# Delaying the turn stage of the fused GNN and FFN pre-norm pipeline by one trip, with the late pairs reordered on three engines

A Trainium2 kernel in raw Bass, reviewed for correctness before it was run.

## The reference

~~~python
import numpy as np
import jax
import jax.numpy as jnp
def _softmax(x, axis=-1):
    return jax.nn.softmax(x, axis=axis)
def _gelu(x):
    return jax.nn.gelu(x, approximate=True)
def _silu(x):
    return jax.nn.silu(x)
def _sigmoid(x):
    return jax.nn.sigmoid(x)
def _layernorm(x, axis=-1, eps=1e-05):
    m = jnp.mean(x, axis=axis, keepdims=True)
    v = jnp.var(x, axis=axis, keepdims=True)
    return (x - m) / jnp.sqrt(v + eps)
def _scatter_add(tgt, idx, src, axis=0):
    return tgt.at[idx].add(src)
def _segment_sum(src, seg, n):
    return jax.ops.segment_sum(src, seg, n)
kernel_name = 'mk_gnn_ffn_d1_gnn_r32_f8c9f7'
def setup_inputs(seed: int=0):
    np.random.seed(seed)
    _w = jnp.asarray
    def _rec_inputs():
        import jax
        import jax.numpy as jnp
        _gk = jax.random.key(seed)
        x = -0.0002117 + 1 * jax.random.normal(jax.random.fold_in(_gk, 1), (3125, 256), jnp.float32)
        src = jax.random.randint(jax.random.fold_in(_gk, 2), (50000,), 0, 3125, jnp.int32)
        dst = jax.random.randint(jax.random.fold_in(_gk, 3), (50000,), 0, 3125, jnp.int32)
        _o = jnp.argsort(dst, stable=True)
        src = src[_o]
        dst = dst[_o]
        edge_weight = jax.random.uniform(jax.random.fold_in(_gk, 12), (50000,), jnp.float32, 0.0, 1)
        return (x, src, dst, edge_weight)
    x, src, dst, edge_weight = _rec_inputs()
    def _L0_gnn_setup():
        import jax, jax.numpy as jnp
        import numpy as np
        N_NODES = 3125
        N_EDGES = 50000
        D_IN = 256
        D_OUT = 256
        key = jax.random.key(seed)
        k1, k2, k3, k4, k5 = jax.random.split(key, 5)
        x = jax.random.normal(k1, (N_NODES, D_IN), dtype=jnp.float32)
        edge_src = jax.random.randint(k2, (N_EDGES,), 0, N_NODES, dtype=jnp.int32)
        edge_dst = jax.random.randint(k3, (N_EDGES,), 0, N_NODES, dtype=jnp.int32)
        edge_val = jax.random.uniform(k4, (N_EDGES,), dtype=jnp.float32)
        stdv = 1.0 / np.sqrt(D_OUT)
        weight = jax.random.uniform(k5, (D_IN, D_OUT), dtype=jnp.float32, minval=-stdv, maxval=stdv)
        return {'x': x, 'edge_src': edge_src, 'edge_dst': edge_dst, 'edge_val': edge_val, 'weight': weight}
    _L0_gnn_all = _L0_gnn_setup()
    _L0_gnn_in = {k: v for k, v in _L0_gnn_all.items() if k in ('weight',)}
    del _L0_gnn_all
    def _L0_ffn_setup():
        import math
        import jax, jax.numpy as jnp
        import numpy as np
        CAPACITY_FACTOR = 1.25
        TOP_K = 2
        LN_EPS = 1e-05
        def _layer_norm(x, gamma, beta):
            mu = jnp.mean(x, axis=-1, keepdims=True)
            var = jnp.var(x, axis=-1, keepdims=True)
            return (x - mu) * jax.lax.rsqrt(var + LN_EPS) * gamma + beta
        key = jax.random.key(seed)
        ks = jax.random.split(key, 4)
        B, S, D, F, E = (8, 128, 256, 512, 8)
        x = jax.random.normal(ks[0], (B, S, D), dtype=jnp.float32)
        Wr = jax.random.normal(ks[1], (D, E), dtype=jnp.float32) / np.sqrt(D)
        br = jnp.zeros((E,), jnp.float32)
        W1 = jax.random.normal(ks[2], (E, D, F), dtype=jnp.float32) / np.sqrt(D)
        b1 = jnp.zeros((E, F), jnp.float32)
        W2 = jax.random.normal(ks[3], (E, F, D), dtype=jnp.float32) / np.sqrt(F)
        b2 = jnp.zeros((E, D), jnp.float32)
        gamma = jnp.ones((D,), jnp.float32)
        beta = jnp.zeros((D,), jnp.float32)
        return {'x': x, 'Wr': Wr, 'br': br, 'W1': W1, 'b1': b1, 'W2': W2, 'b2': b2, 'gamma': gamma, 'beta': beta}
    _L0_ffn_all = _L0_ffn_setup()
    _L0_ffn_in = {k: v for k, v in _L0_ffn_all.items() if k in ('Wr', 'br', 'W1', 'b1', 'W2', 'b2', 'gamma', 'beta')}
    del _L0_ffn_all
    return {'x': x, 'src': src, 'dst': dst, 'edge_weight': edge_weight, 'L0_gnn_weight': _L0_gnn_in['weight'], 'L0_ffn_Wr': _L0_ffn_in['Wr'], 'L0_ffn_br': _L0_ffn_in['br'], 'L0_ffn_W1': _L0_ffn_in['W1'], 'L0_ffn_b1': _L0_ffn_in['b1'], 'L0_ffn_W2': _L0_ffn_in['W2'], 'L0_ffn_b2': _L0_ffn_in['b2'], 'L0_ffn_gamma': _L0_ffn_in['gamma'], 'L0_ffn_beta': _L0_ffn_in['beta']}
def reference(x, src, dst, edge_weight, L0_gnn_weight, L0_ffn_Wr, L0_ffn_br, L0_ffn_W1, L0_ffn_b1, L0_ffn_W2, L0_ffn_b2, L0_ffn_gamma, L0_ffn_beta):
    import jax
    import jax.numpy as jnp
    def _L0_gnn_ref(x, edge_src, edge_dst, edge_val, weight):
        import jax, jax.numpy as jnp
        import numpy as np
        N_NODES = 3125
        N_EDGES = 50000
        D_IN = 256
        D_OUT = 256
        msgs = x[edge_src] * edge_val[:, None]
        agg = jax.ops.segment_sum(msgs, edge_dst, num_segments=x.shape[0])
        return agg @ weight
    def _L0_ffn_ref(x, Wr, br, W1, b1, W2, b2, gamma, beta):
        import math
        import jax, jax.numpy as jnp
        import numpy as np
        CAPACITY_FACTOR = 1.25
        TOP_K = 2
        LN_EPS = 1e-05
        def _layer_norm(x, gamma, beta):
            mu = jnp.mean(x, axis=-1, keepdims=True)
            var = jnp.var(x, axis=-1, keepdims=True)
            return (x - mu) * jax.lax.rsqrt(var + LN_EPS) * gamma + beta
        B, S, D = x.shape
        E = Wr.shape[1]
        N = B * S
        K = TOP_K
        logits = jnp.mean(x, axis=1) @ Wr + br
        routing_weights = jax.nn.softmax(logits, axis=-1)
        capacity = float(math.ceil(N * CAPACITY_FACTOR / E))
        expected_loads = routing_weights.sum(axis=0) * (N / B)
        scale = jnp.where(expected_loads > capacity, capacity / expected_loads, 1.0)
        routing_weights = jax.nn.softmax(routing_weights * scale, axis=-1)
        rw_tok = jnp.broadcast_to(routing_weights[:, None, :], (B, S, E)).reshape(N, E)
        top_w, top_i = jax.lax.top_k(rw_tok, K)
        top_w = jax.nn.softmax(top_w, axis=-1)
        xf = x.reshape(N, D)
        h = jax.nn.gelu(jnp.einsum('nd,edf->enf', xf, W1) + b1[:, None, :], approximate=False)
        y = jnp.einsum('enf,efd->end', h, W2) + b2[:, None, :]
        w_dense = jnp.zeros((N, E), x.dtype).at[jnp.arange(N)[:, None], top_i].add(top_w)
        out = jnp.einsum('ne,end->nd', w_dense, y).reshape(B, S, D)
        out = _layer_norm(out + x, gamma, beta)
        return out
    x = x + _L0_gnn_ref(_layernorm(x, axis=-1), src, dst, edge_weight, L0_gnn_weight)
    x = x + _L0_ffn_ref(_layernorm(x, axis=-1)[None], L0_ffn_Wr, L0_ffn_br, L0_ffn_W1, L0_ffn_b1, L0_ffn_W2, L0_ffn_b2, L0_ffn_gamma, L0_ffn_beta)[0]
    return x
_drawn_inputs = setup_inputs
def setup_inputs(seed=0):
    import zlib
    import numpy as np
    out = dict(_drawn_inputs(seed))
    spreads = {'L0_ffn_br': (0.0, 0.1),
     'L0_ffn_b1': (0.0, 0.491),
     'L0_ffn_b2': (0.0, 0.332),
     'L0_ffn_gamma': (1.0, 0.2),
     'L0_ffn_beta': (0.0, 0.1)}
    factors = {'L0_ffn_Wr': 8.0}
    for name, (base, spread) in spreads.items():
        noise = np.random.default_rng([zlib.crc32(name.encode()), seed]).standard_normal(out[name].shape)
        drawn = base * np.exp(spread * noise) if base else spread * noise
        out[name] = jnp.asarray(drawn.astype(out[name].dtype))
    for name, factor in factors.items():
        out[name] = (out[name] * factor).astype(out[name].dtype)
    return out
~~~

## The kernel before

This version passed the check below.

Parts that the change does not touch are left out, as marked.

~~~python
import math
from contextlib import ExitStack
import concourse.bass as bass
from concourse import mybir
ALU = mybir.AluOpType
ACT = mybir.ActivationFunctionType
AX = mybir.AxisListType
F32 = mybir.dt.float32
F32R = mybir.dt.float32r
I32 = mybir.dt.int32
U32 = mybir.dt.uint32
P = 128
EPS = 1e-5
CHUNKS = 4
GROUP = CHUNKS * P
WIN = 40
SLOTS = 7
SUM_BANKS = 4
SUM_GAP = 3
LAG = 3
POOL_TILES = 2
FUSE = 3
FUSE_SLOT = 2
SPAN_TILES = 3
HALVES = 2
TILE_AFTER = (2, 5, 7)
SUM_AFTER = (3, 6, 7)
CAPACITY_FACTOR = 1.25
PREP_SRC, PREP_REL, PREP_FLAG, PREP_ALL = 1, 5, 13, 17
ROUTE_COLS, ROUTE_MAX0, ROUTE_MAX1, ROUTE_TOP, ROUTE_PAIR, ROUTE_DENSE, ROUTE_BIAS = 1, 4, 12, 16, 17, 23, 26
ROOT_MAGIC = float(0x5F3759DF)
NEWTON = 3
NEWTON_STEPS = 3 + 4 * NEWTON
def gnn_moe(nc, x, src, dst, edge_weight, gnn_w, wr, br, w1, b1, w2, b2, gamma, beta, table, out):
# ... lines 35 to 37 left out
    KD = dim // P
    FB = hidden // P
    HB = 2 * FB
# ... lines 41 to 43 left out
    even = full // 16 * 16
    rounds = groups // SLOTS
    assert groups == rounds * SLOTS and groups == full + 1 and groups <= P
    tiles = -(-nodes // P)
    tail = nodes - (tiles - 1) * P
# ... lines 49 to 52 left out
    pairs = tiles // 2
    early = rounds - FUSE
    late = [(k, min(2, tiles - 2 * k), (k - early + 1) % 2) for k in range(early, pairs + 1)]
    assert len(late) == 2 and tiles == 2 * pairs + 1
    first_checked = SLOTS * FUSE + FUSE_SLOT - LAG
    assert first_checked + SLOTS * early == groups - 1
    SPAN = SPAN_TILES * P
    spans = tiles // SPAN_TILES
    assert tiles == spans * SPAN_TILES + 1 and spans % 2 == 0
    tiles_up = (spans + 1) * SPAN_TILES
    LAST = ((1, 0, SPAN_TILES), (0, SPAN_TILES, SPAN_TILES + 1))
    capacity = float(math.ceil(nodes * CAPACITY_FACTOR / experts))
    with ExitStack() as ctx:
        def sb(name, shape, dt=F32):
            return ctx.enter_context(nc.sbuf_tensor(name, shape, dt))
        def sem(name):
            return ctx.enter_context(nc.semaphore(name))
# ... lines 70 to 114 left out
        with ExitStack() as early_ctx:
            def sb1(name, shape, dt=F32):
                return early_ctx.enter_context(nc.sbuf_tensor(name, shape, dt))
# ... lines 118 to 147 left out
            first_i = sb1("first_i", [P, windows], I32)
            first = sb1("first", [P, windows])
            g_key = sb1("g_key", [P, CHUNKS])
            g_idx = sb1("g_idx", [P, 1], I32)
# ... lines 152 to 176 left out
        ps = [ctx.enter_context(nc.psum_tensor(f"ps{i}", [P, 512], F32)) for i in range(3)]
        ps_sum = [ctx.enter_context(nc.psum_tensor(f"ps_sum{i}", [P, 512], F32)) for i in range(SUM_BANKS)]
        ps_r = ctx.enter_context(nc.psum_tensor("ps_r", [P, 512], F32))
# ... lines 180 to 244 left out
        def _(sp):
# ... lines 246 to 251 left out
            for to, of, done, ready in ((src_rows, src, src_in, 2), (wgt_rows, edge_weight, wgt_in, 3),
                                        (dst_rows, dst, dst_in, None)):
                by_group = of[0:full * GROUP].rearrange("(g e) -> g e", e=GROUP)
                if ready is not None:
                    sp.wait_ge(zeroed, ready)
                sp.dma_start(to[0:even, :], by_group[0:even, :]).then_inc(done, 16)
# ... lines 258 to 286 left out
            def store(q, b):
                sp.dma_start(out[bass.ds(SPAN * q, SPAN), :].rearrange("(t p) d -> p t d", p=P),
                             y_out[:, b, :, :]).then_inc(stored[b], 16)
            with sp.Fori(0, spans // 2 - 1) as i:
                for b in range(2):
                    sp.wait_ge(y_made, 2 * i + b + 1)
# ... lines 293 to 302 left out
        def _(pool):
            pool.memset(ident[:, :], 0.0).then_inc(ident_set, 1)
            pool.wait_ge(ident_set, 1)
            pool.affine_select(out=ident[:, :], in_=ident[:, :], compare_op=ALU.not_equal, fill=1.0, base=0,
                               pattern=[[-1, P]], channel_multiplier=1).then_inc(ident_set, 1)
            pool.iota(iota_i[:, :], pattern=[[1, WIN]], base=0, channel_multiplier=0).then_inc(counted, 1)
            pool.iota(first_i[:, :], pattern=[[WIN, windows]], base=0, channel_multiplier=0).then_inc(counted, 1)
            pool.iota(need_i[:, 0:SLOTS * (early + 1)], pattern=[[2 * P, early + 1], [0, SLOTS]], base=2 * P,
                      channel_multiplier=0).then_inc(counted, 1)
            for j, (lo, hi) in enumerate(batches):
# ... lines 313 to 324 left out
            for s in range(SLOTS):
                pool.wait_ge(slot_ready, s + 1)
                gather_group(s)
            with pool.Fori(1, rounds) as i:
                for s in range(SLOTS):
                    pool.wait_ge(slot_ready, SLOTS * i + s + 1)
# ... lines 331 to 334 left out
            with pool.If(flag < 1):
                with pool.Fori(0, groups) as g:
                    for c in range(CHUNKS):
                        pool.wait_ge(gen_idx, CHUNKS * g + c + 1)
# ... lines 339 to 352 left out
            def finish(q, b, n, stores):
                y, at = y_out[:, b, 0:n, :], x_sb[:, bass.ds(SPAN_TILES * q, n), :]
                if stores is not None:
                    pool.wait_ge(stored[b], stores)
                pool.wait_ge(o_normed, q + 1)
# ... lines 358 to 367 left out
            add_bias(4, 0, SPAN_TILES)
            with pool.Fori(1, spans // 2 - 1) as i:
                for b in range(2):
                    finish(2 * i + b, b, SPAN_TILES, 16 * i)
# ... lines 372 to 374 left out
        def _(act):
# ... lines 376 to 380 left out
            def norm_batch(j):
                act.wait_ge(n_scaled, 2 * j + 2)
                for t in range(batches[j][0], batches[j][1] - POOL_TILES):
                    a = act.activation(xn[:, t, :], x_sb[:, t, :], ACT.Identity, bias=n_shift[:, t:t + 1],
                                       scale=n_rstd[:, t:t + 1])
                a.then_inc(n_act, 1)
            root_batch(0)
            for j in range(1, len(batches)):
                root_batch(j)
                norm_batch(j - 1)
            norm_batch(len(batches) - 1)
            def high_rows(i, s, first):
                if not (first and s < SUM_GAP):
                    act.wait_ge(summed, SLOTS * i + s - SUM_GAP + 1)
                act.wait_ge(gathered[s], 16 * CHUNKS * (i + 1))
                if not first:
                    act.sem_inc(passed, 1)
                at = bass.ds(SLOTS * i + s, 1)
                for c in range(CHUNKS):
                    a = act.activation(x_h[:, s % SUM_BANKS, c, :], raw[:, s, c, :], ACT.Copy,
                                       scale=wgt_t[:, at, c:c + 1].rearrange("p a c -> p (a c)"))
                a.then_inc(x_high, 1)
            def copy_pair(k, n, b):
                if isinstance(k, int) and k >= early:
                    act.wait_ge(projected, k - 1)
                act.copy(agg_pair[:, b, :, 0:n * P], agg_t[:, :, bass.ds(2 * P * k, n * P)]).then_inc(copied, 1)
            def root_pair(k, n, b):
                act.wait_ge(t_stat, 2 * k + 2)
                act.activation(t_dev[:, b, 0:n], t_mv[:, b, 0:n, 1], ACT.Sqrt, bias=eps[:, 0:1]).then_inc(t_rooted, 1)
            def norm_pair(k, n, b):
                act.wait_ge(t_scaled, 2 * k + 2)
                if isinstance(k, int) and k >= early:
                    act.wait_ge(z_turned, k - 1)
                for t in range(n):
                    at = bass.ds(2 * k + t, 1)
                    a = act.activation(z_pair[:, b, t, :], x_sb[:, at, :].rearrange("p a d -> p (a d)"),
                                       ACT.Identity, bias=z_shift[:, at], scale=z_rstd[:, at])
                a.then_inc(z_made, 1)
            def high_pair(k, n, b):
                act.wait_ge(z_turned, k + 1)
                act.copy(zt_h[:, :, bass.ds(2 * P * k, n * P)],
                         ps_turn[b][:, 0:KD * n * P].rearrange("p (k n) -> p k n", k=KD)).then_inc(z_high, 1)
            act.wait_ge(evacuated, 3 * CHUNKS)
            for s in range(SLOTS):
                high_rows(0, s, True)
            with act.Fori(1, FUSE) as i:
                for s in range(SLOTS):
                    high_rows(i, s, False)
            act.wait_ge(prep, PREP_FLAG)
            flag = act.value_load(regular[0:1, 0:1])
            def act_fused(i, first):
                for s in range(SLOTS):
                    high_rows(i, s, False)
                    if s == 1 and not first:
                        high_pair(i - FUSE - 1, 2, 0)
                    if s == FUSE_SLOT:
                        act.wait_ge(added, SLOTS * i + s - LAG)
                        act.sem_inc(passed, 1)
                        copy_pair(i - FUSE, 2, 0)
                    if s == 5:
                        root_pair(i - FUSE, 2, 0)
                    if s == 6:
                        norm_pair(i - FUSE, 2, 0)
            def act_late(started):
                q, r = late
                act.wait_ge(added, groups - 1)
                copy_pair(*q)
                act.wait_ge(added, groups)
                copy_pair(*r)
                if started:
                    high_pair(early - 1, 2, 0)
                for stage, pair in ((root_pair, q), (norm_pair, q), (root_pair, r), (norm_pair, r),
                                    (high_pair, q), (high_pair, r)):
                    stage(*pair)
            with act.If(flag > 0):
                act_fused(FUSE, True)
                with act.Fori(FUSE + 1, rounds) as i:
                    act_fused(i, False)
                act_late(True)
            with act.Else():
                with act.Fori(FUSE, rounds) as i:
                    for s in range(SLOTS):
                        high_rows(i, s, False)
                act.wait_ge(summed, groups)
                with act.Fori(0, groups) as g:
                    for c in range(CHUNKS):
                        act.wait_ge(gen_mm, windows * CHUNKS * g + windows * c + 1)
                        act.copy(g_idx[:, 0:1], idx_t[:, bass.ds(g, 1), c:c + 1].rearrange("p a c -> p (a c)")
                                 ).then_inc(gen_idx, 1)
                        act.wait_ge(gen_gather, 16 * CHUNKS * g + 16 * c + 16)
                        act.sem_inc(passed, 1)
                        act.activation(x_h[:, 0, 0, :], raw[:, 0, 0, :], ACT.Copy,
                                       scale=wgt_t[:, bass.ds(g, 1), c:c + 1].rearrange("p a c -> p (a c)")
                                       ).then_inc(gen_high, 1)
                act.wait_ge(gen_done, 1)
                with act.Fori(0, early) as k:
                    copy_pair(k, 2, 0)
                    root_pair(k, 2, 0)
                    norm_pair(k, 2, 0)
                    high_pair(k, 2, 0)
                act_late(False)
            act.activation(spare[:, 0:1], eps[0:1, :], ACT.Exp)
            act.wait_ge(route_v, ROUTE_MAX0)
            act.activation(r_exp[:, :], logit[:, :], ACT.Exp, accum_out=r_s[:, 1:2]).then_inc(route_a, 1)
            act.wait_ge(route_v, ROUTE_MAX1)
            act.activation(r_exp[:, :], r_w[:, :], ACT.Exp, accum_out=r_s[:, 3:4]).then_inc(route_a, 1)
            act.wait_ge(route_v, ROUTE_PAIR)
            act.activation(top_w[:, :], r_s[:, 6:8], ACT.Exp, accum_out=r_s[:, 5:6]).then_inc(route_a, 1)
            act.activation(spare[:, 1:2], eps[0:1, :], ACT.Gelu)
            for e in range(2):
                which = act.value_load(top_i[0:1, e:e + 1], min_val=0, max_val=experts - 1)
                act.copy(b1_s[:, e, :], b1_all[:, bass.ds(which, 1), :].rearrange("p a f -> p (a f)")
                         ).then_inc(b1_picked, 1)
            for n in range(2 * HALVES):
                e, at = n // HALVES, slice(n % HALVES * hidden // HALVES, (n % HALVES + 1) * hidden // HALVES)
                act.wait_ge(w1_in[n], 16)
                act.copy(w1_h[:, e, :, at], w1_raw[:, e, :, at]).then_inc(w1_high, 1)
            act.wait_ge(b1_picked, 2)
            def gelu_span(q, b, cols, free):
                for m in range(HB):
                    n = HB * q + m
                    if m == 0 and free is not None:
                        act.wait_ge(l2_done, free)
                    act.wait_ge(l1_done, n + 1)
                    bias = b1_s[:, m // FB, m % FB:m % FB + 1]
                    act.activation(h_h[:, b, m, 0:cols], ps_hidden[m % 4][:, 0:cols], ACT.Gelu, bias=bias)
                    if not (isinstance(n, int) and n < 2):
                        act.wait_ge(h_low, n - 1)
                    act.activation(h_x[:, m % 2, 0:cols], ps_hidden[m % 4][:, 0:cols], ACT.Gelu,
# ... lines 510 to 514 left out
            gelu_span(1, 1, SPAN, None)
            with act.Fori(1, spans // 2) as i:
                for b in range(2):
                    gelu_span(2 * i + b, b, SPAN, SPAN_TILES * (2 * i + b - 1))
# ... lines 519 to 530 left out
        def _(pe):
            pe.wait_ge(ident_set, 2)
            n = 0
            for rows, wait in ((src_f, (prep, PREP_SRC)), (rel_f, (prep, PREP_REL)), (wgt_rows, (wgt_in, 48)),
                               (dst_f, None)):
                if wait is not None:
                    pe.wait_ge(*wait)
                for c in range(CHUNKS):
# ... lines 539 to 542 left out
                    n += 1
            pe.transpose(ps_r[0:1, 0:groups], g_min[0:groups, :], ident[0:groups, 0:groups]).then_inc(turned, 1)
            pe.transpose(ps_r[0:1, P:P + groups], g_max[0:groups, :], ident[0:groups, 0:groups]).then_inc(turned, 1)
            pe.wait_ge(small_in, 16 * 6)
            pe.wait_ge(constants, 4)
            pe.matmul(ps_sum[0][:, 0:2 * dim], ones[:, :], gb_row[:, :], start=True, stop=True).then_inc(turned, 1)
            pe.transpose(ps_sum[1][:, 0:experts * FB], b1_rows[:, :],
                         ident[0:experts * FB, 0:experts * FB]).then_inc(turned, 1)
            pe.wait_ge(prep, PREP_ALL)
            pe.matmul(ps_r[:, 0:KD], ident[:, :], zero2[:, :], start=True, stop=False, skip_group_check=True)
            def sum_group(i, s, first):
                g = SLOTS * i + s
                pe.wait_ge(built, g + 1)
                if not (first and s < SUM_GAP):
                    pe.wait_ge(added, g - SUM_GAP + 1)
                pe.wait_ge(x_low, g + 1)
                for k in range(KD):
                    n = 0
                    for part in (x_h, x_l):
                        for c in range(CHUNKS):
                            mm = pe.matmul(ps_sum[s % SUM_BANKS][:, WIN * k:WIN * k + WIN],
                                           part[:, s % SUM_BANKS, c, P * k:P * k + P], onehot[:, s % SUM_BANKS, c, :],
                                           start=(n == 0), stop=(n == 2 * CHUNKS - 1))
                            n += 1
                mm.then_inc(summed, 1)
            def project(k, n, b):
                pe.wait_ge(copied, k + 1)
                if isinstance(k, int) and k >= early:
                    pe.wait_ge(x1_made, k - 1)
                for t in range(n):
                    for h in range(KD):
                        mm = pe.matmul(ps_project[b][:, dim * t:dim * t + dim], agg_pair[:, b, h, P * t:P * t + P],
                                       gw_sb[:, h, :], start=(h == 0), stop=(h == KD - 1))
                mm.then_inc(projected, 1)
            def turn(k, n, b, last=False):
                pe.wait_ge(z_made, k + 1)
                if isinstance(k, int) and k >= early:
                    pe.wait_ge(z_low, k - 1)
                for t in range(n):
                    for h in range(KD):
                        at = P * (n * h + t)
                        mm = pe.transpose(ps_turn[b][:, at:at + P], z_pair[:, b, t, P * h:P * h + P], ident[:, :])
                mm.then_inc(z_turned, 1)
                for t in range(n):
                    for h in range(KD):
                        mm = pe.matmul(ps_r[:, h:h + 1], z_pair[:, b, t, P * h:P * h + P], ones_col[:, :],
                                       start=False, stop=(last and t == n - 1), skip_group_check=True)
                mm.then_inc(z_counted, 1)
            for s in range(SLOTS):
                sum_group(0, s, True)
            with pe.Fori(1, FUSE) as i:
                for s in range(SLOTS):
                    sum_group(i, s, False)
            def pe_fused(i):
                for s in range(SLOTS):
                    sum_group(i, s, False)
                    if s == FUSE_SLOT:
                        project(i - FUSE, 2, 0)
                    if s == SLOTS - 1:
                        turn(i - FUSE, 2, 0)
            def pe_late():
                q, r = late
                project(*q)
                project(*r)
                turn(*q)
                turn(*r, last=True)
            pe.wait_ge(gw_in, 16)
            flag = pe.value_load(regular[0:1, 0:1])
            with pe.If(flag > 0):
                with pe.Fori(FUSE, rounds) as i:
                    pe_fused(i)
                pe_late()
            with pe.Else():
                with pe.Fori(FUSE, rounds) as i:
                    for s in range(SLOTS):
                        sum_group(i, s, False)
                pe.sem_inc(gen_mm, 1)
                with pe.Fori(0, groups) as g:
                    for c in range(CHUNKS):
                        pe.wait_ge(gen_low, CHUNKS * g + c + 1)
                        pe.sem_inc(passed, 1)
                        with pe.Fori(0, windows) as v:
                            step = windows * CHUNKS * g + windows * c + v
                            pe.wait_ge(gen_hot, step + 1)
                            for k in range(KD):
                                for part in (x_h, x_l):
                                    mm = pe.matmul(ps_sum[0][:, WIN * k:WIN * k + WIN],
                                                   part[:, 0, 0, P * k:P * k + P], onehot[:, 0, 0, :],
                                                   start=(part is x_h), stop=(part is x_l))
                            mm.then_inc(gen_mm, 1)
                with pe.Fori(0, early) as k:
                    project(k, 2, 0)
                    turn(k, 2, 0)
                pe_late()
            pe.wait_ge(route_v, ROUTE_COLS)
            for k in range(KD):
                mm = pe.matmul(ps_r[0:1, 8:8 + experts], col_mean[:, k:k + 1], wr_sb[:, k, :],
                               start=(k == 0), stop=(k == KD - 1))
            mm.then_inc(route_p, 1)
            pe.wait_ge(route_v, ROUTE_DENSE)
            pe.matmul(ps_r[:, 16:18], ones[:, :], top_w[:, :], start=True, stop=True).then_inc(route_p, 1)
            pe.matmul(ps_r[0:experts, P:2 * P], dense[:, 0, :], ones[:, :], start=True, stop=True).then_inc(route_p, 1)
            pe.wait_ge(route_v, ROUTE_DENSE + 2)
            pe.matmul(ps_r[:, 256:256 + dim], dense_b[:, :], b2_sb[:, :], start=True, stop=True).then_inc(route_p, 1)
            def block1(q, m, cols, at, first):
                e, f = m // FB, m % FB
                if first:
                    pe.wait_ge(w1_low, HALVES * m // FB + 1)
                if first and m == 3:
                    pe.wait_ge(route_v, ROUTE_BIAS)
                if not (first and m < 4):
                    pe.wait_ge(gelu_done, HB * q + m - 3)
                n = 0
                for wt, z in ((w1_h, zt_h), (w1_h, zt_l), (w1_l, zt_h)):
                    for k in range(KD):
                        mm = pe.matmul(ps_hidden[m % 4][:, 0:cols], wt[:, e, k, f * P:f * P + P], z[:, k, at],
                                       start=(n == 0), stop=(n == 3 * KD - 1))
                        n += 1
                mm.then_inc(l1_done, 1)
            def tile2(q, b, j, first):
                if first and j == 0:
                    pe.wait_ge(w2_low, 2)
                if j == 0:
                    pe.wait_ge(h_low, HB * q + HB)
                if not (first and j < 2):
                    pe.wait_ge(o_made, SPAN_TILES * q + j - 1)
                n = 0
                for h, wt in ((h_h, w2_h), (h_h, w2_l), (h_l, w2_h)):
                    for m in range(HB):
                        mm = pe.matmul(ps_sum[(SPAN_TILES * b + j) % SUM_BANKS][:, 0:dim],
                                       h[:, b, m, j * P:j * P + P], wt[:, m // FB, m % FB, :],
                                       start=(n == 0), stop=(n == 3 * HB - 1))
                        n += 1
                mm.then_inc(l2_done, 1)
            def layers(q, b, cols, at, first=False):
                for m in range(HB):
                    block1(q, m, cols, at, False)
                    if m in TILE_AFTER:
                        tile2(q - 1, 1 - b, TILE_AFTER.index(m), first)
            for m in range(HB):
                block1(0, m, SPAN, slice(0, SPAN), True)
            layers(1, 1, SPAN, slice(SPAN, 2 * SPAN), first=True)
            with pe.Fori(1, spans // 2) as i:
                for b in range(2):
                    layers(2 * i + b, b, SPAN, bass.ds(2 * SPAN * i + SPAN * b, SPAN))
            layers(spans, 0, P, slice(spans * SPAN, spans * SPAN + P))
            tile2(spans, 0, 0, False)
        @block.vector
        def _(dve):
# ... lines 692 to 740 left out
            dve.tensor_copy(iota[:, :], iota_i[:, :]).then_inc(counted, 1)
            dve.tensor_copy(first[:, :], first_i[:, :]).then_inc(counted, 1)
            dve.tensor_copy(need_f[:, 0:SLOTS * (early + 1)], need_i[:, 0:SLOTS * (early + 1)]).then_inc(counted, 1)
            n = CHUNKS
            for to in (rel_t, wgt_t, dst_t):
# ... lines 746 to 773 left out
            dve.wait_ge(prep, PREP_ALL)
            def build(i, s, first):
                g = SLOTS * i + s
                if not (first and s < SUM_GAP):
                    dve.wait_ge(summed, g - SUM_GAP + 1)
                dve.tensor_tensor(onehot[:, s % SUM_BANKS, :, :], iota[:, :].unsqueeze(1).to_broadcast([P, CHUNKS, WIN]),
                                  rel_t[:, bass.ds(g, 1), :].rearrange("p a c -> p (a c)").unsqueeze(2).to_broadcast(
                                      [P, CHUNKS, WIN]), ALU.is_equal).then_inc(built, 1)
            def low_rows(i, s):
# ... lines 783 to 791 left out
                dve.sem_inc(passed, 1)
                dve.tensor_copy(idx_slot[:, s, :], idx_t[:, bass.ds(g + SLOTS, 1), :].rearrange("p a c -> p (a c)")
                                ).then_inc(slot_ready, 1)
            def window_of(g):
                return dve.value_load(base_i[0:1, bass.ds(g, 1)], min_val=0, max_val=nodes - 1)
            def add_sums(g, s, base=None):
                if base is None:
                    base = window_of(g)
                dve.wait_ge(summed, g + 1)
                if not (isinstance(g, int) and g == 0):
                    dve.wait_ge(added, g)
                window = agg_t[:, :, bass.ds(base, WIN)]
                dve.tensor_tensor(window, window,
                                  ps_sum[s % SUM_BANKS][:, 0:KD * WIN].rearrange("p (k w) -> p k w", k=KD),
                                  ALU.add).then_inc(added, 1)
            def make_x1(k, n, b):
                at = x_sb[:, bass.ds(2 * k, n), :]
                dve.wait_ge(projected, k + 1)
                dve.tensor_tensor(at, at, ps_project[b][:, 0:n * dim].rearrange("p (t d) -> p t d", t=n),
                                  ALU.add).then_inc(x1_made, 1)
                dve.wait_ge(x1_made, k + 1)
                dve.sem_inc(passed, 1)
                for t in range(n):
                    bn = dve.bn_stats(t_stats[:, b, t, :],
                                      x_sb[:, bass.ds(2 * k + t, 1), :].rearrange("p a d -> p (a d)"))
                bn.then_inc(t_stat, 1)
                dve.wait_ge(t_stat, 2 * k + 1)
                dve.sem_inc(passed, 1)
                for t in range(n):
                    bn = dve.bn_aggr(t_mv[:, b, t, :], t_stats[:, b, t, :])
                bn.then_inc(t_stat, 1)
            def scale_pair(k, n, b):
                at = bass.ds(2 * k, n)
                dve.wait_ge(t_rooted, k + 1)
                dve.reciprocal(z_rstd[:, at], t_dev[:, b, 0:n]).then_inc(t_scaled, 1)
                dve.wait_ge(t_scaled, 2 * k + 1)
                dve.scalar_tensor_tensor(out=z_shift[:, at], in0=t_mv[:, b, 0:n, 0], scalar=-1.0,
                                         in1=z_rstd[:, at], op0=ALU.mult, op1=ALU.mult).then_inc(t_scaled, 1)
            def low_pair(k, n, b):
                dve.wait_ge(z_high, k + 1)
                at = bass.ds(2 * P * k, n * P)
                dve.tensor_tensor(zt_l[:, :, at], ps_turn[b][:, 0:KD * n * P].rearrange("p (k n) -> p k n", k=KD),
                                  zt_h[:, :, at].bitcast(F32), ALU.subtract).then_inc(z_low, 1)
            for s in range(SLOTS):
                build(0, s, True)
                if s >= LAG:
                    add_sums(s - LAG, s - LAG)
                low_rows(0, s)
            def dve_step(i, s):
                build(i, s, False)
                add_sums(SLOTS * i + s - LAG, (s - LAG) % SLOTS)
                low_rows(i, s)
            def last_sums():
                bases = [window_of(g) for g in range(groups - LAG, groups)]
                for g, base in zip(range(groups - LAG, groups), bases):
                    add_sums(g, g % SLOTS, base)
            def dve_late(started):
                q, r = late
                make_x1(*q)
                scale_pair(*q)
                if started:
                    low_pair(early - 1, 2, 0)
                make_x1(*r)
                scale_pair(*r)
                low_pair(*q)
            with dve.Fori(1, FUSE) as i:
                for s in range(SLOTS):
                    dve_step(i, s)
            flag = dve.value_load(regular[0:1, 0:1])
            def dve_fused(i, first):
                for s in range(SLOTS):
                    dve_step(i, s)
                    if s == 2 and not first:
                        low_pair(i - FUSE - 1, 2, 0)
                    if s == 4:
                        make_x1(i - FUSE, 2, 0)
                    if s == 5:
                        scale_pair(i - FUSE, 2, 0)
            with dve.If(flag > 0):
                dve_fused(FUSE, True)
                with dve.Fori(FUSE + 1, rounds) as i:
                    dve_fused(i, False)
                last_sums()
                dve_late(True)
            with dve.Else():
                with dve.Fori(FUSE, rounds) as i:
                    for s in range(SLOTS):
                        dve_step(i, s)
                last_sums()
                with dve.Fori(0, groups) as g:
                    gat = bass.ds(g, 1)
                    rel_g = rel_t[:, gat, :].rearrange("p a c -> p (a c)")
                    dst_g = dst_t[:, gat, :].rearrange("p a c -> p (a c)")
                    dve.tensor_scalar(g_key[:, :], rel_g, float(WIN), None, ALU.is_ge).then_inc(gen_key, 1)
                    dve.wait_ge(gen_key, 3 * g + 1)
                    dve.scalar_tensor_tensor(out=g_key[:, :], in0=dst_g, scalar=1.0, in1=g_key[:, :],
                                             op0=ALU.add, op1=ALU.mult).then_inc(gen_key, 1)
                    dve.wait_ge(gen_key, 3 * g + 2)
                    dve.tensor_scalar(g_key[:, :], g_key[:, :], -1.0, None, ALU.add).then_inc(gen_key, 1)
                    dve.wait_ge(gen_key, 3 * g + 3)
                    for c in range(CHUNKS):
                        done = CHUNKS * g + c
                        dve.wait_ge(gen_high, done + 1)
                        dve.sem_inc(passed, 1)
                        dve.scalar_tensor_tensor(out=x_l[:, 0, 0, :], in0=raw[:, 0, 0, :],
                                                 scalar=wgt_t[:, gat, c:c + 1].rearrange("p a c -> p (a c)"),
                                                 in1=x_h[:, 0, 0, :].bitcast(F32), op0=ALU.mult,
                                                 op1=ALU.subtract).then_inc(gen_low, 1)
                        with dve.Fori(0, windows) as v:
                            step = windows * done + v
                            dve.tensor_scalar(g_hit[:, 0:1], g_key[:, c:c + 1], first[:, bass.ds(v, 1)], None,
                                              ALU.subtract).then_inc(gen_win, 1)
                            dve.wait_ge(gen_win, step + 1)
                            dve.tensor_scalar(onehot[:, 0, 0, :], iota[:, :], g_hit[:, 0:1], None,
                                              ALU.is_equal).then_inc(gen_hot, 1)
                            dve.wait_ge(gen_mm, step + 2)
                            window = agg_t[:, :, bass.ds(WIN * v, WIN)]
                            dve.tensor_tensor(window, window,
                                              ps_sum[0][:, 0:KD * WIN].rearrange("p (k w) -> p k w", k=KD),
                                              ALU.add).then_inc(gen_add, 1)
                            dve.wait_ge(gen_add, step + 1)
                dve.sem_inc(gen_done, 1)
                with dve.Fori(0, early) as k:
                    make_x1(k, 2, 0)
                    scale_pair(k, 2, 0)
                    low_pair(k, 2, 0)
                dve_late(False)
            r = late[1]
            count = [0]
# ... lines 921 to 966 left out
            def make_res(q, b):
                if not (isinstance(q, int) and q < 2):
                    dve.wait_ge(o_made, SPAN_TILES * (q - 1))
                    dve.sem_inc(passed, 1)
# ... lines 971 to 975 left out
            def low_block(q, b, m, cols):
                dve.wait_ge(gelu_done, HB * q + m + 1)
                dve.tensor_tensor(h_l[:, b, m, 0:cols], h_x[:, m % 2, 0:cols], h_h[:, b, m, 0:cols].bitcast(F32),
                                  ALU.subtract).then_inc(h_low, 1)
            def sum_tile(q, b, j, reused=True):
                if j == 0:
                    dve.wait_ge(res_biased, q + 1)
# ... lines 983 to 1042 left out
            for m in range(HB):
                low_block(1, 1, m, SPAN)
                if m in SUM_AFTER:
                    sum_tile(0, 0, SUM_AFTER.index(m), reused=False)
            make_res(2, 0)
            with dve.Fori(1, spans // 2) as i:
                for b in (1, 0):
                    q = 2 * i - b
# ... lines 1051 to 1101 left out
_INS = ["x", "src", "dst", "edge_weight", "L0_gnn_weight", "L0_ffn_Wr", "L0_ffn_br", "L0_ffn_W1", "L0_ffn_b1",
        "L0_ffn_W2", "L0_ffn_b2", "L0_ffn_gamma", "L0_ffn_beta"]
def kernel(**inputs):
# ... lines 1105 to 1107 left out
    from concourse.bass_utils import run_bass_kernel_spmd as _run
    nc = _bacc.Bacc("TRN2", target_bir_lowering=False, num_devices=1)
    arrays, args = {}, []
    for name in _INS:
        a = _np.ascontiguousarray(inputs[name])
        arrays[f"in_{name}_dram"] = a
        args.append(nc.dram_tensor(f"in_{name}_dram", a.shape, _mybir.dt.from_np(a.dtype), kind="ExternalInput").ap())
    out = nc.dram_tensor("out_0_dram", inputs["x"].shape, _mybir.dt.float32, kind="ExternalOutput").ap()
    table = nc.dram_tensor("table", inputs["x"].shape, _mybir.dt.float32).ap()
# ... lines 1117 to 1120 left out
~~~

## The change

The change takes the transposes of a normalised pair off the end of a fused trip, where TensorE would stand waiting for ScalarE's normalisation. `turn` for pair k now runs after the first `sum_group` of the next trip, and the matching `high_pair` and `low_pair` move a little later. After the loop, the last early pair is turned behind the two late projections, so the late pairs' statistics and normalisation start sooner. VectorE also loads the last three window bases before the branch, which takes those loads off the critical tail.

~~~diff
--- before.py
+++ after.py
@@ -430,14 +430,14 @@
             flag = act.value_load(regular[0:1, 0:1])
             def act_fused(i, first):
                 for s in range(SLOTS):
                     high_rows(i, s, False)
-                    if s == 1 and not first:
-                        high_pair(i - FUSE - 1, 2, 0)
                     if s == FUSE_SLOT:
                         act.wait_ge(added, SLOTS * i + s - LAG)
                         act.sem_inc(passed, 1)
                         copy_pair(i - FUSE, 2, 0)
+                        if not first:
+                            high_pair(i - FUSE - 1, 2, 0)
                     if s == 5:
                         root_pair(i - FUSE, 2, 0)
                     if s == 6:
                         norm_pair(i - FUSE, 2, 0)
@@ -446,12 +446,13 @@
                 act.wait_ge(added, groups - 1)
                 copy_pair(*q)
                 act.wait_ge(added, groups)
                 copy_pair(*r)
+                root_pair(*q)
+                norm_pair(*q)
                 if started:
                     high_pair(early - 1, 2, 0)
-                for stage, pair in ((root_pair, q), (norm_pair, q), (root_pair, r), (norm_pair, r),
-                                    (high_pair, q), (high_pair, r)):
+                for stage, pair in ((root_pair, r), (norm_pair, r), (high_pair, q), (high_pair, r)):
                     stage(*pair)
             with act.If(flag > 0):
                 act_fused(FUSE, True)
                 with act.Fori(FUSE + 1, rounds) as i:
@@ -592,27 +593,30 @@
                 sum_group(0, s, True)
             with pe.Fori(1, FUSE) as i:
                 for s in range(SLOTS):
                     sum_group(i, s, False)
-            def pe_fused(i):
+            def pe_fused(i, first):
                 for s in range(SLOTS):
                     sum_group(i, s, False)
+                    if s == 0 and not first:
+                        turn(i - FUSE - 1, 2, 0)
                     if s == FUSE_SLOT:
                         project(i - FUSE, 2, 0)
-                    if s == SLOTS - 1:
-                        turn(i - FUSE, 2, 0)
-            def pe_late():
+            def pe_late(started):
                 q, r = late
                 project(*q)
                 project(*r)
+                if started:
+                    turn(early - 1, 2, 0)
                 turn(*q)
                 turn(*r, last=True)
             pe.wait_ge(gw_in, 16)
             flag = pe.value_load(regular[0:1, 0:1])
             with pe.If(flag > 0):
-                with pe.Fori(FUSE, rounds) as i:
-                    pe_fused(i)
-                pe_late()
+                pe_fused(FUSE, True)
+                with pe.Fori(FUSE + 1, rounds) as i:
+                    pe_fused(i, False)
+                pe_late(True)
             with pe.Else():
                 with pe.Fori(FUSE, rounds) as i:
                     for s in range(SLOTS):
                         sum_group(i, s, False)
@@ -632,9 +636,9 @@
                             mm.then_inc(gen_mm, 1)
                 with pe.Fori(0, early) as k:
                     project(k, 2, 0)
                     turn(k, 2, 0)
-                pe_late()
+                pe_late(False)
             pe.wait_ge(route_v, ROUTE_COLS)
             for k in range(KD):
                 mm = pe.matmul(ps_r[0:1, 8:8 + experts], col_mean[:, k:k + 1], wr_sb[:, k, :],
                                start=(k == 0), stop=(k == KD - 1))
@@ -841,28 +845,28 @@
                 build(i, s, False)
                 add_sums(SLOTS * i + s - LAG, (s - LAG) % SLOTS)
                 low_rows(i, s)
             def last_sums():
-                bases = [window_of(g) for g in range(groups - LAG, groups)]
-                for g, base in zip(range(groups - LAG, groups), bases):
+                for g, base in zip(range(groups - LAG, groups), last_bases):
                     add_sums(g, g % SLOTS, base)
             def dve_late(started):
                 q, r = late
                 make_x1(*q)
                 scale_pair(*q)
+                make_x1(*r)
                 if started:
                     low_pair(early - 1, 2, 0)
-                make_x1(*r)
                 scale_pair(*r)
                 low_pair(*q)
             with dve.Fori(1, FUSE) as i:
                 for s in range(SLOTS):
                     dve_step(i, s)
             flag = dve.value_load(regular[0:1, 0:1])
+            last_bases = [window_of(g) for g in range(groups - LAG, groups)]
             def dve_fused(i, first):
                 for s in range(SLOTS):
                     dve_step(i, s)
-                    if s == 2 and not first:
+                    if s == 3 and not first:
                         low_pair(i - FUSE - 1, 2, 0)
                     if s == 4:
                         make_x1(i - FUSE, 2, 0)
                     if s == 5:
~~~

## The check

The check is the build for the chip, then a run in the instruction-level simulator with its race detector on. The run must end, and the outputs must be finite and agree with the reference within bounds. The ways it can end:

A. it passes
B. a data race: two accesses to the same memory (SBUF, PSUM or DRAM) that nothing orders, a PSUM bank conflict among them
C. a semaphore race: a wait that different increments can meet, or an increment or clear that is not ordered with a wait and can change what the wait sees
D. deadlock or hang: instructions wait on each other for ever, whether the build finds the cycle, the simulator stops, or the run times out
E. NaN or inf turns up in an output or on the way
F. wrong values: finite, but they differ from the reference by more than the check allows
G. a read of memory that was never written or still holds another tile's data, or an access out of bounds
H. the build refuses the kernel: no space, an operand or instruction that the hardware rules do not allow, or a check of the builder such as low-precision accumulation
I. the chip stops the program with an error

## The review, before the run

The constants are groups 98, rounds 14, tiles 25 and early 11. The late pairs are q = (11, 2, b=1) and r = (12, 1, b=0).

**Trip counts.** Trip 3 is peeled on TensorE, as it already was on ScalarE and VectorE. Trips 4 to 13 turn pairs 0 to 9, and `pe_late(True)` turns 10, 11 and 12. `high_pair` and `low_pair` cover the same indices, so `z_turned`, `z_high` and `z_counted` still end at the same totals. The Else branch passes False and keeps its old order on TensorE.

**Deadlock in the loop.** `turn(i-4)` needs `z_made` i-3, given by `norm_pair` at the end of trip i-1. `high_pair(i-4)` on ScalarE needs that turn, which needs only `sum_group(i,0)` before it. `low_pair` at s=3 follows `high_rows(i,3)`, which comes after `high_pair`. No cycle.

**Deadlock in the tail.** `project(11)` and `project(12)` need copies 12 and 13, both issued first on ScalarE. `turn(10)` needs `z_made` 11, from trip 13. `low_pair(10)` needs `high_pair(10)`. `scale_pair(12)` needs `root_pair(12)`, which needs `make_x1(12)`, now ahead of `low_pair(10)`. No cycle.

**ps_turn[0].** `turn(i-3)` in trip i+1 follows `pe.wait_ge(built, g + 1)` for group 7(i+1). VectorE issues that build after `low_pair(i-4)` of trip i. `turn(10)` follows `sum_group(13,6)`, hence `low_pair(9)`. `turn(12)` waits for `z_low` 11. Safe.

**ps_project and agg_pair.** Order is unchanged: in the loop `copy_pair(k+1)` follows `root_pair(k)`, which follows `make_x1(k)`. The late projections keep their `x1_made` waits. The bank assignments are not shown, but the reordering seems to add no sharing.

**t_mv, t_stats, t_dev.** `make_x1(12)` reuses b=0 after `scale_pair(10)`, which waited on `t_rooted`. Safe.

**last_bases.** `base_i` is finished before `dve.wait_ge(prep, PREP_ALL)`, so the earlier loads see final values. Three registers live longer, which is a small build risk.

**z_pair[:, 0] inside the loop.** `turn` reads it twice: in the transposes ending in `mm.then_inc(z_turned, 1)`, then in the column-count matmuls ending in `mm.then_inc(z_counted, 1)`. `norm_pair(i-3)` overwrites it at s=6. By then `high_rows(i,6)` has waited for `summed` 7i+4, so `sum_group(i,3)` is complete. That group follows the whole of `turn(i-4)` on TensorE, so both sets of reads are covered.

**z_pair[:, 0] in the tail.** This place deserves the least trust. `norm_pair(12)` has b=0 and t=0 and overwrites `z_pair[:, 0, 0, :]`, which held pair 10. Its guard is `act.wait_ge(z_turned, k - 1)`, that is 11, and this covers only the transposes of `turn(10)`. The count matmuls come after that increment and still read `z_pair[:, b, t, ...]` as their stationary operand.

Before the change, `turn(10)` stood ahead of `project(12)` on TensorE. `projected` 13 then led through `make_x1(12)`, `t_stat` and `t_scaled` 26 to `norm_pair(12)`, and covered the counts. Now `pe_late` issues `project(*r)` first and `turn(early - 1, 2, 0)` after it, so that chain says nothing of the count reads.

The remaining paths are `z_turned` 11 to `high_pair(10)`, `z_high` 11 to `low_pair(10)`, and `t_rooted` 13 to `scale_pair(12)`. None starts after the count matmuls, and nothing in this chain waits for `z_counted` 11. The read and the overwrite are unordered.

In time, a PSUM copy, a root and VectorE work lie between, so values would probably be right. A detector that follows semaphores rather than elapsed time should still report it.

**Numerics.** The accumulation order into `ps_r[:, 0:KD]` is unchanged, and so are the arithmetic and dtypes.

Chances: A 0.24, B 0.66, C 0.02, D 0.03, E 0.005, F 0.015, G 0.01, H 0.015, I 0.005.

Forecast: B

## The result

The version failed with a data race.

~~~text
RaceCondition: Single-core race (core 0)
WRITE(z_pair) without proper synchronization with prior op READ(z_pair) which is PE instruction #1724, but this WRITE is only synchronized with PE instructions through #1723.
Prior Instruction I-2607 :  PE Matmult out=[dt.float32@ps_r_set:[[512, 128], [1, 1]]] in=[dt.float32@ones_col_set:[[1, 128], [1, 1]], dt.float32@z_pair_set:[[1024, 128], [1, 128]]] start_tensor_calc=False stop_tensor_calc=False tile_size=(128, 128) tile_position=(0, 0) 
Current Instruction I-1246 : ACT Activation wait:S[z_turned]>=11 out=[dt.float32@z_pair_set:[[1024, 128], [1, 256]]] in=[dt.float32@x_sb_set+6144:[[6912, 128], [1, 256]], dt.float32@z_shift_set+24:[[27, 128], [1, 1]], dt.float32@z_rstd_set+24:[[27, 128], [1, 1]], 0] func=ActivationFunctionType.Identity  update:S[z_made]++1
~~~

## The repair

A later version passed the same check. Against the failing version:

~~~diff
--- before.py
+++ after.py
@@ -404,19 +404,19 @@
                 if isinstance(k, int) and k >= early:
                     act.wait_ge(projected, k - 1)
                 act.copy(agg_pair[:, b, :, 0:n * P], agg_t[:, :, bass.ds(2 * P * k, n * P)]).then_inc(copied, 1)
             def root_pair(k, n, b):
                 act.wait_ge(t_stat, 2 * k + 2)
                 act.activation(t_dev[:, b, 0:n], t_mv[:, b, 0:n, 1], ACT.Sqrt, bias=eps[:, 0:1]).then_inc(t_rooted, 1)
             def norm_pair(k, n, b):
                 act.wait_ge(t_scaled, 2 * k + 2)
                 if isinstance(k, int) and k >= early:
-                    act.wait_ge(z_turned, k - 1)
+                    act.wait_ge(z_counted, k - 1)
                 for t in range(n):
                     at = bass.ds(2 * k + t, 1)
                     a = act.activation(z_pair[:, b, t, :], x_sb[:, at, :].rearrange("p a d -> p (a d)"),
                                        ACT.Identity, bias=z_shift[:, at], scale=z_rstd[:, at])
                 a.then_inc(z_made, 1)
             def high_pair(k, n, b):
                 act.wait_ge(z_turned, k + 1)
                 act.copy(zt_h[:, :, bass.ds(2 * P * k, n * P)],
                          ps_turn[b][:, 0:KD * n * P].rearrange("p (k n) -> p k n", k=KD)).then_inc(z_high, 1)
~~~

## Why

**The fault.** `norm_pair` on ScalarE overwrites a `z_pair` buffer while count matmuls on TensorE may still be reading it. `turn` reads `z_pair` twice. The first read is the transposes, closed by `mm.then_inc(z_turned, 1)`. The second is the column-count matmuls into `ps_r`, closed by `mm.then_inc(z_counted, 1)`. The reuse guard in `norm_pair` was `act.wait_ge(z_turned, k - 1)`, which covers only the first.

**Which pair.** With tiles 25 and early 11, `late` is (11, 2, 1) and (12, 1, 0). The reported write reads `x_sb_set+6144`, which is 24 × 256, so it is tile 24: pair 12, b = 0, t = 0. It waits for `S[z_turned]>=11`, which is k - 1 for k = 12. The previous user of b = 0 is pair 10.

**The instruction numbers.** KD is 2. TensorE issues the following up to the end of the transposes of `turn(10)`:

- preparation: 16 + 2 + 2 + 1 = 21, taking one transpose for each pass of the loop whose body is left out
- group sums: 98 × 16 = 1568
- projections 0 to 11 at 4 each, and projection 12 at 2: 50
- turns 0 to 9 at 8 each: 80
- the transposes of `turn(10)`: 4

The sum is 1723, the last instruction the write is synchronised through. Number 1724 is then the first count matmul of `turn(10)`. The message agrees: its output is column 0 of `ps_r`, and its `z_pair` operand starts at offset 0 and spans 128 columns. The count also shows that the `flag > 0` path ran, since the Else path issues far more matmuls before `turn(10)`.

**Why it was clean before.** The guard was already incomplete. Earlier, `turn(10)` ended trip 13, ahead of both late projections. `project(12)` therefore followed the count matmuls in TensorE order. Its `projected` increment led through `make_x1(12)`, `t_stat`, `root_pair(12)`, `scale_pair(12)` and `t_scaled` 26 to `norm_pair(12)`. That chain ordered the count reads before the overwrite by accident.

The new `pe_late` issues `project(*r)` and then `turn(early - 1, 2, 0)`, so the chain starts before the reads. What remains starts at `z_turned` 11, through `high_pair(10)` and `low_pair(10)`, and so ends at the transposes.

**The repair.** It is one line: `act.wait_ge(z_counted, k - 1)`. For k = 12 it waits for 11, the increment on the last count matmul of `turn(10)`. That matmul follows the transposes on TensorE, so the new wait also covers what the old one did.

It cannot block. `turn(10)` waits for `z_made` 11 and stands behind `project(11)` and `project(12)`, which wait for `copied` 12 and 13 and `x1_made` 10 and 11; none of these depends on `norm_pair(12)`. For k = 11 the line waits for `z_counted` 10, given by `turn(9)` in trip 13. Pair 11 is the first user of b = 1, so there the wait protects no earlier read.

This cures the fault: it names the last reader, and the new schedule stays. The version passed the same check. The other parts of the change, such as `last_bases`, the moved `low_pair` and the moved `high_pair`, needed no repair.

**Not settled.** Only one read is named, though the write of 256 columns also covers the second count matmul of t = 0. The Else path, where `turn` still precedes the next projection, was not run by the failing version up to its stop. Moving `project(*r)` back behind `turn(early - 1, 2, 0)` should also restore the order; not run.

## On a chip

By the code nothing orders the overwrite behind the count matmuls, and the Trainium skill page "Trainium Architecture — The Big Picture" calls unsynchronised access to the same memory by independent engines a real hazard. If the overwrite came first, the column sums in `ps_r` would mix in pair 12's rows, and so feed wrong means into the routing. The copy, the subtraction and the statistics work of `high_pair(10)`, `low_pair(10)` and `scale_pair(12)` lie between, so the reads would most likely finish first; that is inference from the code and was not run on a chip.

## The review in hindsight

The review named the fault and the letter. The deciding step was to list both reads of `z_pair` in `turn` and to set the guard against the later one: "this covers only the transposes of `turn(10)`". The tool's wait, `S[z_turned]>=11`, and the named reader, a matmul into `ps_r`, are the ones it gave.

It then asked why the earlier version had passed. It found that `projected` 13 had carried the order, and that the new `pe_late` takes it away. Following the remaining paths, and seeing that "None starts after the count matmuls", closed the case.

It also separated the loop from the tail correctly. Inside the loop the `summed` wait in `high_rows` covers the counts; in the tail there is no such group after `turn(10)`. No real flaw shows. It could have added the TensorE instruction count, which gives 1723 and 1724 if each pass of the left-out loop issues one transpose, and that of the four count matmuls of `turn(10)` the two with t = 0 overlap the write.

## What to carry to other kernels

When a stage is moved on one engine, list every reader of each buffer it uses and check that the reuse wait covers the last read on each engine that reads it, not the first alone. A guard that is too early can pass for as long as another chain happens to cover it, so work out which chain carried the order before the move and whether it still starts behind the read. Check the tail after a loop apart from the loop, since the waits that cover a buffer inside the trips may have no counterpart there.
